# A change to a kernel

A Trainium2 kernel in Tile. Each change is traced through the code before it is run; then its result is given, and at the end why.

## The inputs

From the reference program:

~~~python
kernel_name = 'mk_decoder_preln_d1_seqx_r4_d495e4'
~~~

The reference program's inputs, by name, type and shape:

~~~text
x: float32 [2, 1024, 256]
ctx_1024: float32 [2, 154, 256]
fside_Bx16xSxS2_0: float32 [2, 16, 1024, 154]
mask_Bx16xSxS2_bk1: bool [2, 16, 1024, 154]
L0_attn_w_qkv: float32 [256, 768]
L0_attn_w_out: float32 [512, 256]
L0_attn_alpha: float32 [16]
L0_attn_beta: float32 [16]
L0_xattn_Wq: float32 [256, 1024]
L0_xattn_bq: float32 [1024]
L0_xattn_Wk: float32 [256, 1024]
L0_xattn_bk: float32 [1024]
L0_xattn_Wv: float32 [256, 1024]
L0_xattn_bv: float32 [1024]
L0_xattn_Wo: float32 [1024, 256]
L0_xattn_bo: float32 [256]
L0_ffn_gate_w: float32 [8, 256]
L0_ffn_gate_b: float32 [8]
L0_ffn_w1: float32 [8, 256, 352]
L0_ffn_b1: float32 [8, 352]
L0_ffn_w3: float32 [8, 256, 352]
L0_ffn_b3: float32 [8, 352]
L0_ffn_w2: float32 [8, 352, 256]
L0_ffn_b2: float32 [8, 256]
L0_ffn_sw1: float32 [256, 352]
L0_ffn_sb1: float32 [352]
L0_ffn_sw3: float32 [256, 352]
L0_ffn_sb3: float32 [352]
L0_ffn_sw2: float32 [352, 256]
L0_ffn_sb2: float32 [256]
~~~

## The kernel

This version passes the check below. Parts that the changes do not touch are left out, as marked.

~~~python
from contextlib import ExitStack
import concourse.bass as bass
import concourse.tile as tile
from concourse import mybir
from concourse.masks import make_identity
from concourse._compat import with_exitstack
F32 = mybir.dt.float32
U8 = mybir.dt.uint8
I32 = mybir.dt.int32
AF = mybir.ActivationFunctionType
ALU = mybir.AluOpType
AX = mybir.AxisListType
P = 128
BLK = 512
TPB = BLK // P
LN_EPS = 1e-5
DEN_EPS = 1e-6
MASKED = 2.0**64
FLOOR = 2.0**60
@with_exitstack
def tile_decoder_layer(
    ctx: ExitStack,
# ... lines 23 to 50 left out
):
    nc = tc.nc
    B, T, D = x.shape
    H, SK = fside.shape[1], fside.shape[3]
    E, _, HID = w1.shape
    DK = Wq.shape[1] // H
    ND = D // P
    NBB = T // BLK
    NBLK = B * NBB
    NO = Wq.shape[1] // P
    HG = 4
    KR = SK - P
    HP = 64
    NR = 2 * H
    HCH = [(c * P, min(P, HID - c * P)) for c in range((HID + P - 1) // P)]
    NHC = len(HCH)
    NTOK = B * T
    NB = 2 * NTOK // P + E - 1
    REG = NTOK + 1
    PSUM = bass.MemoryType.PSUM
    const = ctx.enter_context(tc.tile_pool(name="const", bufs=1))
    resid = ctx.enter_context(tc.tile_pool(name="resid", bufs=1))
    small = ctx.enter_context(tc.tile_pool(name="small", bufs=3))
    xnp = ctx.enter_context(tc.tile_pool(name="xn", bufs=2))
    rwp = ctx.enter_context(tc.tile_pool(name="rw", bufs=1))
    xctx = ExitStack()
    xconst = xctx.enter_context(tc.tile_pool(name="xconst", bufs=1))
    ps_mm = ctx.enter_context(tc.tile_pool(name="ps_mm", bufs=3, space=PSUM))
    ps_tp = ctx.enter_context(tc.tile_pool(name="ps_tp", bufs=1, space=PSUM))
    ps_sc = ctx.enter_context(tc.tile_pool(name="ps_sc", bufs=2, space=PSUM))
    turns = [-(10**6)]
    def mm_tile():
        turns[0] += 1
        if turns[0] > 0 and turns[0] % 4 == 0:
            return tp_tile()
        return ps_mm.tile([P, 512], F32, tag="mm", name="mm")
    def tp_tile():
        return ps_tp.tile([P, 512], F32, tag="tp", name="tp")
    def sc_tile():
        return ps_sc.tile([P, 2, 512], F32, tag="sc", name="sc")
    ident = const.tile([P, P], F32, tag="ident", name="ident")
    make_identity(nc, ident)
    xr = [resid.tile([P, TPB, D], F32, tag=f"xr{i}", name=f"xr{i}") for i in range(NBLK)]
    def load_x(blk, parts=1):
        b, r = divmod(blk, NBB)
        n = TPB // parts
        for i in range(parts):
            q0 = r * BLK + i * n * P
            nc.sync.dma_start(
                out=xr[blk][:, i * n : (i + 1) * n, :],
                in_=x[b, q0 : q0 + n * P, :].rearrange("(t p) d -> p t d", p=P),
            )
    load_x(0, 2)
    Wq_sb = xconst.tile([P, ND, NO * P], F32, tag="Wq", name="Wq_sb")
    bq_sb = const.tile([P, NO], F32, tag="bq", name="bq_sb")
    bk_sb = const.tile([P, NO], F32, tag="bk", name="bk_sb")
    bv_sb = const.tile([P, NO], F32, tag="bv", name="bv_sb")
    bo_bc = const.tile([P, D], F32, tag="bo", name="bo_bc")
    iota_f = const.tile([P, NB], F32, tag="iota_f", name="iota_f")
    part_f = const.tile([P, 1], F32, tag="part_f", name="part_f")
    U_sb = const.tile([P, P], F32, tag="U", name="U_sb")
    ones_sb = const.tile([P, P], F32, tag="ones", name="ones_sb")
    gT_sb = const.tile([P, ND, E], F32, tag="gT", name="gT_sb")
    gb_bc = const.tile([P, E], F32, tag="gb", name="gb_bc")
    b1_sb = const.tile([P, NHC, E + 1], F32, tag="b1", name="b1_sb")
    b3_sb = const.tile([P, NHC, E + 1], F32, tag="b3", name="b3_sb")
    kT = xconst.tile([P, NO, B * SK], F32, tag="kT", name="kT")
    v_sb = xconst.tile([P, B, H * DK], F32, tag="v", name="v_sb")
    vr_sb = xconst.tile([P, B, H * DK], F32, tag="vr", name="vr_sb")
# ... lines 120 to 125 left out
    keep = const.tile([P, E * TPB], F32, tag="keep", name="keep")
    keep2 = const.tile([P, E * 2], F32, tag="keep2", name="keep2")
# ... lines 128 to 130 left out
    part_i = const.tile([P, 1], I32, tag="part_i", name="part_i")
    nc.gpsimd.iota(part_i, pattern=[[0, 1]], base=0, channel_multiplier=1)
    nc.vector.tensor_copy(part_f, part_i)
    iota_i = const.tile([P, NB], I32, tag="iota_i", name="iota_i")
    nc.gpsimd.iota(iota_i, pattern=[[1, NB]], base=0, channel_multiplier=0)
    nc.vector.tensor_copy(iota_f, iota_i)
    tok2 = const.tile([P, NTOK // P], F32, tag="tok2", name="tok2")
# ... lines 138 to 142 left out
    halves = const.tile([P, E], F32, tag="halves", name="halves")
    nc.vector.tensor_scalar_mul(halves, iota_f[:, :E], 0.5)
    DX = D + 2
    x_tab = tc.dram_tile([E * REG, DX], F32, name="x_tab")
    y_tab = tc.dram_tile([2 * NTOK + P, D], F32, name="y_tab")
    half = const.tile([P, 1], F32, tag="half", name="half")
    nc.gpsimd.memset(half, -0.5)
    rank = const.tile([P, E], F32, tag="rank", name="rank")
    for e in range(E):
        nc.gpsimd.memset(rank[:, e : e + 1], float(E - e))
    def layernorm_early(blk, lnT):
        src = xr[blk]
        first = blk == 0
        st = small.tile([P, TPB, 6], F32, tag="st", name="st")
        mv = small.tile([P, TPB, 2], F32, tag="mv", name="mv")
        rstd = small.tile([P, TPB], F32, tag="rstd", name="rstd")
        nmr = small.tile([P, TPB], F32, tag="nmr", name="nmr")
# ... lines 160 to 170 left out
        xn = xnp.tile([P, TPB, DX], F32, tag="xn", name="xn")
# ... lines 172 to 194 left out
    def layernorm(blk, lnT, xn, t0=0, nt=TPB):
        src = xr[blk]
        tiles = range(t0, t0 + nt)
        st = small.tile([P, TPB, 6], F32, tag="st", name="st")
        mv = small.tile([P, TPB, 2], F32, tag="mv", name="mv")
# ... lines 200 to 204 left out
        rstd = small.tile([P, TPB], F32, tag="rstd", name="rstd")
        some = slice(t0, t0 + nt)
# ... lines 207 to 230 left out
    def ln_tiles(blk):
        return (
            resid.tile([P, ND, BLK], F32, tag=f"lnT{blk}", name=f"lnT{blk}"),
            xnp.tile([P, TPB, DX], F32, tag="xn", name="xn"),
        )
    def lnT_tile(blk):
        return resid.tile([P, ND, BLK], F32, tag=f"lnT{blk}", name=f"lnT{blk}")
    lnTq = {}
    kw = xctx.enter_context(tc.tile_pool(name="kw", bufs=1))
    bctx = ExitStack()
    def pool(name, bufs, **kw_):
        return bctx.enter_context(
            tc.tile_pool(name=name, bufs=bufs, reuse_waits="tile", **kw_)
        )
# ... lines 245 to 249 left out
    lp = linear.enter_context(tc.tile_pool(name="lp", bufs=2, side="right"))
    weights = ExitStack()
    wk = weights.enter_context(tc.tile_pool(name="wk", bufs=1, side="right"))
    ab = kw.tile([NR, 1], F32, tag="ab", name="ab")
    nc.sync.dma_start(out=ab, in_=alpha_beta)
    wqkv_sb = kw.tile([P, ND, 3 * D], F32, tag="wqkv", name="wqkv_sb")
    nc.sync.dma_start(out=wqkv_sb, in_=w_qkv.rearrange("(c p) o -> p c o", p=P))
    load_x(1)
    ctxT_sb = wk.tile([P, ND, B * SK], F32, tag="ctxT", name="ctxT_sb")
    nc.sync.dma_start(out=ctxT_sb, in_=ctxT.rearrange("(c p) k -> p c k", p=P))
    nc.sync.dma_start(out=bk_sb, in_=bk)
    Wk_sb = wk.tile([P, ND, NO * P], F32, tag="Wk", name="Wk_sb")
    nc.sync.dma_start(out=Wk_sb, in_=Wk.rearrange("(c p) o -> p c o", p=P))
    Wv_sb = wk.tile([P, ND, H * DK], F32, tag="Wv", name="Wv_sb")
    nc.sync.dma_start(out=Wv_sb, in_=Wv.rearrange("(c p) o -> p c o", p=P))
    wout_sb = kw.tile([P, 2 * ND, D], F32, tag="wout", name="wout_sb")
    nc.sync.dma_start(out=wout_sb, in_=w_out.rearrange("(c p) o -> p c o", p=P))
    for blk in range(2, NBLK):
# ... lines 268 to 277 left out
    HD = D // H
    NX = 2 * ND
    TG = P // NR
    TQ = BLK // TG
    sel = kw.tile([P, NX, NR], F32, tag="sel", name="sel")
    selT = kw.tile([P, NX * P], F32, tag="selT", name="selT")
    decay = kw.tile([P, NX], F32, tag="decay", name="decay")
    def rows_of(j):
        return slice(j * NR, (j + 1) * NR)
    def make_selT(j):
        st = selT[rows_of(j), :]
        nc.gpsimd.memset(st, 1.0)
        nc.gpsimd.affine_select(
            out=st, in_=st, compare_op=ALU.is_ge, fill=0.0, base=0,
            pattern=[[1, NX * P]], channel_multiplier=-HD,
        )
        nc.gpsimd.affine_select(
            out=st, in_=st, compare_op=ALU.is_ge, fill=0.0, base=HD - 1,
            pattern=[[-1, NX * P]], channel_multiplier=HD,
        )
    def make_sel():
        nc.gpsimd.memset(sel, 1.0)
        nc.gpsimd.affine_select(
            out=sel, in_=sel, compare_op=ALU.is_ge, fill=0.0, base=0,
            pattern=[[P, NX], [-HD, NR]], channel_multiplier=1,
        )
        nc.gpsimd.affine_select(
            out=sel, in_=sel, compare_op=ALU.is_ge, fill=0.0, base=HD - 1,
            pattern=[[-P, NX], [HD, NR]], channel_multiplier=-1,
        )
# ... lines 308 to 320 left out
    ctx2 = wk.tile([P, ND, B, KR], F32, tag="ctx2", name="ctx2")
    v2 = wk.tile([B * KR, H * DK], F32, tag="v2", name="v2")
    nbk = wk.tile([P, NO], F32, tag="nbk", name="nbk")
    def prepare_kv():
        for b in range(B):
            nc.gpsimd.tensor_copy(ctx2[:, :, b, :], ctxT_sb[:, :, b * SK + P : (b + 1) * SK])
        nc.gpsimd.memset(vr_sb, 0.0)
        nc.gpsimd.tensor_scalar(nbk, bk_sb, -1.0 / (MASKED * float(DK) ** 0.5), None, ALU.mult)
    def keys(o):
        ps = mm_tile()
        for c in range(ND):
            nc.tensor.matmul(
                ps[:, : B * SK], lhsT=Wk_sb[:, c, o * P : (o + 1) * P],
                rhs=ctxT_sb[:, c, :], start=(c == 0), stop=(c == ND - 1),
            )
        nc.scalar.activation(
            kT[:, o, :], ps[:, : B * SK], AF.Identity, bias=nbk[:, o : o + 1],
            scale=-1.0 / (MASKED * float(DK) ** 0.5),
        )
    def vals(b, n0):
        ps = mm_tile()
        for c in range(ND):
            nc.tensor.matmul(
                ps, lhsT=ctxT_sb[:, c, b * SK : b * SK + P],
                rhs=Wv_sb[:, c, n0 : n0 + 512],
                start=(c == 0), stop=(c == ND - 1),
            )
        nc.scalar.copy(v_sb[:, b, n0 : n0 + 512], ps)
# ... lines 349 to 366 left out
    def bias_rows():
        b_rows = wk.tile([E + 1, 2 * HID], F32, tag="brow", name="b_rows")
        for i, bt in enumerate((b1_sb, b3_sb)):
            tp = mm_tile()
            for c, (h0, hn) in enumerate(HCH):
                nc.tensor.transpose(
                    tp[: E + 1, h0 : h0 + hn], bt[:hn, c, :], ident[:hn, :hn]
                )
            nc.scalar.copy(b_rows[:, i * HID : (i + 1) * HID], tp[: E + 1, :HID])
        nc.sync.dma_start(out=b_tab, in_=b_rows)
    later = []
    mapped = []
    state = [
        lp.tile([P, 2, NX], F32, tag=f"state{b}", name=f"state{b}", bufs=1) for b in range(B)
    ]
    class Linear:
        def __init__(self, blk):
            self.blk = blk
            self.b, self.r = divmod(blk, NBB)
            self.k, self.q, self.rks = {}, {}, {}
        def begin(self):
            self.num = lp.tile([P, NX, BLK], F32, tag="num", name="num", bufs=1)
            self.rden = lp.tile([P, TQ], F32, tag="rden", name="rden", bufs=1)
        def project(self, o):
            ps = mm_tile()
            for c in range(ND):
                nc.tensor.matmul(
                    ps, lhsT=wqkv_sb[:, c, o * P : (o + 1) * P], rhs=lnTa[self.blk][:, c, :],
                    start=(c == 0), stop=(c == ND - 1),
                )
            return ps
        def make(self, what, c):
            dst = lp.tile([P, BLK], F32, tag=what, name=what)
            getattr(self, what)[c] = dst
            ps = self.project(c + (ND if what == "k" else 0))
            e = lp.tile([P, BLK], F32, tag="e", name="e")
            nc.scalar.activation(e, ps, AF.Exp)
            nc.scalar.activation(dst, ps, AF.Relu)
            mapped.append(
                lambda: nc.vector.scalar_tensor_tensor(dst, e, 1.0, dst, ALU.min, ALU.add)
            )
        def make_v(self, c):
            ps = self.project(2 * ND + c)
            k = self.k[c]
            later.append(lambda: nc.vector.tensor_tensor(k, ps, k, ALU.mult))
        def scan(self, kv, c, f, out, data):
            xi = f * ND + c
            at = state[self.b][:, kv, xi : xi + 1]
            nc.vector.tensor_tensor_scan(
                out, decay[:, xi : xi + 1].to_broadcast([P, BLK]), data,
                at if self.r else 0.0, ALU.mult, ALU.add,
            )
            if self.r < NBB - 1:
                nc.vector.tensor_copy(at, out[:, BLK - 1 :])
        def scan_k(self, c, f):
            self.rks[c, f] = lp.tile([P, BLK], F32, tag="rks", name="rks", bufs=4)
            self.scan(0, c, f, self.rks[c, f], self.k[c])
        def times_q(self, c, f):
            nc.vector.tensor_tensor(self.rks[c, f], self.rks[c, f], self.q[c], ALU.mult)
        def scan_kv(self, c, f):
            self.scan(1, c, f, self.num[:, f * ND + c, :], self.k[c])
        def num_q(self, c, f):
            n = self.num[:, f * ND + c, :]
            nc.vector.tensor_tensor(n, n, self.q[c], ALU.mult)
# ... lines 431 to 441 left out
            def take():
                nc.vector.tensor_scalar_max(self.rden, den[:, :TQ], DEN_EPS)
                nc.vector.reciprocal(self.rden, self.rden)
# ... lines 445 to 461 left out
        def result(self, t0):
            ps = mm_tile()
            po = ps.rearrange("p (t d) -> p t d", d=D)
            for i in range(2):
                at = (t0 + i) * P
                for xi in range(NX):
                    nc.tensor.matmul(
                        po[:, i, :], lhsT=self.num[:, xi, at : at + P],
                        rhs=wout_sb[:, xi, :], start=(xi == 0), stop=(xi == NX - 1),
                    )
            dst = xr[self.blk][:, t0 : t0 + 2, :]
            later.append(lambda: nc.vector.tensor_tensor(dst, po, dst, ALU.add))
# ... lines 474 to 512 left out
    def take_later():
        for take in mapped + later:
            take()
        mapped.clear()
        later.clear()
# ... lines 518 to 520 left out
    NT = NTOK // P
    book = rwp.tile([P, 3 * NT * E], F32, tag="book", name="book")
    hot = book[:, : 2 * NT * E].rearrange("p (i t e) -> p i t e", i=2, e=E)
    pos = book[:, 2 * NT * E :].rearrange("p (t e) -> p t e", e=E)
    zero = book[:, :DX]
    def add_bo(blk):
        nc.gpsimd.tensor_tensor(
            xr[blk], xr[blk], bo_bc.unsqueeze(1).to_broadcast([P, TPB, D]), ALU.add
        )
    def query_norm(blk):
        lnTq[blk] = lnT_tile(blk)
        yield from layernorm_early(blk, lnTq[blk])
        add_bo(blk)
# ... lines 534 to 539 left out
    with region:
        L = [Linear(blk) for blk in range(NBLK)]
# ... lines 542 to 608 left out
        xq = xnp.tile([P, TPB, DX], F32, tag="xn", name="xn")
# ... lines 610 to 626 left out
    HL = HID - (NHC - 1) * P
    O3, O2 = ND * HID, 2 * ND * HID
    WROW = O2 + NHC * D
# ... lines 630 to 644 left out
    def router(part, blk, lnT, xn, t0, nt):
        tiles = range(t0, t0 + nt)
# ... lines 647 to 653 left out
        lg3 = lg[:, : nt * E].rearrange("p (t e) -> p t e", e=E)
        def wide(ap):
            return ap.unsqueeze(2).to_broadcast([P, nt, E])
        def row(ap):
            return ap.unsqueeze(1).to_broadcast([P, nt, E])
        def both(ap):
            return ap.unsqueeze(1).to_broadcast([P, 2, nt, E])
        m = small.tile([P, nt], F32, tag=f"rm{nt}", name="rm")
        sc = small.tile([P, nt, E], F32, tag=f"rsc{nt}", name="rsc", bufs=2)
        bi = small.tile([P, nt, E], F32, tag=f"rbi{nt}", name="rbi", bufs=2)
        eq = small.tile([P, nt, E], F32, tag=f"req{nt}", name="req", bufs=2)
        m2 = small.tile([P, 2, nt], F32, tag=f"rm2{nt}", name="rm2")
        eq2 = small.tile([P, 2, nt, E], F32, tag=f"req2{nt}", name="req2", bufs=2)
# ... lines 667 to 676 left out
        some = slice(t0, t0 + nt)
# ... lines 678 to 688 left out
        ch = small.tile([P, E, nt], F32, tag=f"rc{nt}", name="rc", bufs=2)
        cc = small.tile([P, E, nt], F32, tag=f"rcc{nt}", name="rcc", bufs=2)
# ... lines 691 to 697 left out
        nc.vector.tensor_reduce(xn[:, some, D + 1], eq, AX.X, ALU.add)
        nc.gpsimd.tensor_copy(xn[:, some, D], tok2[:, ts])
        yield
        pp = mm_tile()
# ... lines 702 to 705 left out
        nc.tensor.matmul(
            pp[:, : nt * E], lhsT=ones_sb, rhs=cc.rearrange("p e t -> p (e t)"),
            start=False, stop=True,
        )
        pt = mm_tile()
        nc.tensor.matmul(pt[:, :E], lhsT=ones_sb, rhs=cc[:, :, nt - 1], start=True, stop=True)
        yield
        nc.vector.tensor_tensor(
            pos[:, ts, :], pp[:, : nt * E].rearrange("p (e t) -> p t e", e=E),
            row(carry[part]), ALU.add,
        )
        nc.vector.tensor_tensor(eq2, hot[:, :, ts, :], both(pos[:, ts, :]), ALU.mult)
        nc.vector.tensor_reduce(m2, eq2, AX.X, ALU.add)
        nc.vector.tensor_copy(slot[:, :, ts], m2)
        nc.vector.tensor_tensor(carry[part + 1], pt[:, :E], carry[part], ALU.add)
        yield
        for t in tiles:
            for i in range(2):
                at = blk * TPB + t
                nc.gpsimd.memset(gap_t, 0.0)
                put = nc.gpsimd.indirect_dma_start(
                    out=x_tab, in_=xn[:, t, :], in_offset=None,
                    out_offset=bass.IndirectOffsetOnAxis(ap=slot[:, i, at : at + 1], axis=0),
                ).ins
                for other in puts:
                    tc.declare_no_dep(put, other, reason="rows of x_tab are written once")
                puts.append(put)
            if t == t0:
                nc.vector.tensor_tensor(eq2, hot[:, :, ts, :], both(sc), ALU.mult)
                nc.vector.tensor_reduce(gate[:, :, ts], eq2, AX.X, ALU.add)
            yield
    puts = []
    gap_t = rwp.tile([P, 1], F32, tag="gap", name="gap_t")
    NT = NTOK // P
    gate = rwp.tile([P, 2, NT], F32, tag="gate", name="gate")
    slot = rwp.tile([P, 2, NT], I32, tag="slot", name="slot")
    carry = [rwp.tile([P, E], F32, tag=f"carry{i}", name=f"carry{i}") for i in range(NBLK + 2)]
    nc.vector.tensor_scalar(carry[0], iota_f[:, :E], float(REG), 1.0, ALU.mult, ALU.add)
    def shared_weights(pool):
        Ws = pool.tile([P, WROW], F32, tag="Ws", name="Ws_sb", bufs=1)
        load_expert(Ws, sw1, sw3, sw2, b2[E : E + 1, :])
        return Ws
    def store(blk, t):
        b, r = divmod(blk, NBB)
        q0 = r * BLK + t * P
        nc.sync.dma_start(out=out[b, q0 : q0 + P, :], in_=xr[blk][:, t, :])
    def shared_expert(blk, pool, Ws_sb, then=None):
        lnT = lnT3[blk][0]
        h_sb = pool.tile([P, NHC, BLK], F32, tag="h", name="h_sb")
        nc.gpsimd.memset(h_sb[HL : HL + 1, NHC - 1, :], 1.0)
        gated = []
        def gate_all():
            for to, of in gated:
                nc.scalar.activation(to, of, AF.Silu)
            gated.clear()
        for c, (h0, hn) in enumerate(HCH):
# ... lines 762 to 772 left out
            a = pool.tile([P, BLK], F32, tag="a", name="a", bufs=2)
# ... lines 774 to 779 left out
            )
            gated.append((h_sb[:hn, c, :], a[:hn, :]))
            if c == NHC - 1:
                gate_all()
# ... lines 784 to 799 left out
    lnT3 = [None] * NBLK
    NG = H // HG
    with bctx:
        ss = [pbz.tile([P, HG, SK], F32, tag=f"s{i}", name=f"s{i}") for i in range(5)]
        srs = [pbz.tile([P, 2, HP], F32, tag=f"sr{i}", name=f"sr{i}") for i in range(6)]
        for t_ in srs:
            nc.gpsimd.memset(t_, 0.0)
        class Group:
            def __init__(self, blk, g):
                self.blk, self.b, self.g = blk, blk // NBB, g
                self.qT, self.fs, self.mk = [], [], []
            def load(self, t):
                q0 = (self.blk % NBB) * BLK + t * P
                for tiles, name, src in ((self.fs, "fs", fside), (self.mk, "mk", mask)):
                    dst = pbf.tile([P, HG, SK], src.dtype, tag=name, name=name)
                    nc.sync.dma_start(
                        out=dst,
                        in_=src[
                            self.b, HG * self.g : HG * (self.g + 1), q0 : q0 + P, :
                        ].rearrange("h p k -> p h k"),
                    )
                    tiles.append(dst)
            def q_proj(self, pair):
                o = 2 * self.g + pair
# ... lines 824 to 829 left out
                def take():
                    qT = pbq.tile([P, BLK], F32, tag="qT", name="qT")
                    nc.scalar.activation(qT, ps, AF.Identity, bias=bq_sb[:, o : o + 1])
                    self.qT.append(qT)
                return take
            def turn(self, t, s, sr):
                if t == 0:
                    self.pT = pbp.tile([P, HG + 1, BLK], F32, tag="pT", name="pT")
# ... lines 838 to 853 left out
            def values(self):
# ... lines 855 to 873 left out
                def take(pair):
                    oT = pbo[0].tile([P, BLK], F32, tag="oT", name="oT")
                    o = 2 * self.g + pair
                    nc.scalar.activation(oT, pss[pair], AF.Identity, bias=bv_sb[:, o : o + 1])
                    oTs[self.blk].append(oT)
                return take
        def score(gr, t):
            sc = sc_tile()
            for pair in range(2):
                for par in range(2):
                    rows = slice(par * DK, (par + 1) * DK)
                    nc.tensor.matmul(
                        sc[:, par, pair * SK : (pair + 1) * SK],
                        lhsT=gr.qT[pair][rows, t * P : (t + 1) * P],
                        rhs=kT[rows, 2 * gr.g + pair, gr.b * SK : (gr.b + 1) * SK],
                        start=True, stop=True,
                    )
            return sc
        def weigh(gr, t, sc, s):
            begun = nc.vector.tensor_tensor(
                s[:, :, :SK].rearrange("p (pair par) k -> p par pair k", par=2),
                sc[:, :, : 2 * SK].rearrange("p par (pair k) -> p par pair k", pair=2),
                gr.fs[t].rearrange("p (pair par) k -> p par pair k", par=2),
                ALU.mult,
            ).ins
            turn_is.append(begun.name)
        def hide(gr, t, s):
            nm = small.tile([P, HG], F32, tag="nm", name="nm")
            for j in range(HG):
                nc.vector.tensor_tensor_reduce(
                    s[:, j, :], s[:, j, :], gr.mk[t][:, j, :], MASKED, FLOOR,
                    ALU.add, ALU.min, nm[:, j : j + 1],
                )
            return nm
        def power(s, nm):
            sums = small.tile([P, HG], F32, tag="sums", name="sums")
            for j in range(HG):
                nc.scalar.activation(
                    s[:, j, :SK], s[:, j, :SK], AF.Exp, bias=nm[:, j : j + 1], scale=-1.0,
                    accum_out=sums[:, j : j + 1],
                )
            return sums
        def divide(s, sr, sums):
            nc.vector.reciprocal(sums, sums)
            nc.gpsimd.tensor_tensor(
                s[:, :, :P], s[:, :, :P], sums.unsqueeze(2).to_broadcast([P, HG, P]), ALU.mult
            )
            nc.gpsimd.tensor_tensor(
                sr[:, :, : 2 * KR].rearrange("p a (h k) -> p a h k", h=2),
                s[:, :, P:SK].rearrange("p (a h) k -> p a h k", a=2),
                sums.rearrange("p (a h) -> p a h", a=2).unsqueeze(3).to_broadcast([P, 2, 2, KR]),
                ALU.mult,
            )
        def project_out(blk, t):
            ps = mm_tile()
            for o in range(NO):
                nc.tensor.matmul(
                    ps[:, :D], lhsT=oTs[blk][o][:, t * P : (t + 1) * P], rhs=Wo_sb[0][:, o, :],
                    start=(o == 0), stop=(o == NO - 1),
                )
            def take():
                dst = xr[blk][:, t, :]
                nc.vector.tensor_tensor(dst, ps[:, :D], dst, ALU.add)
            return take
        parts = [(blk, 0, TPB) for blk in range(NBLK - 1)]
        parts += [(NBLK - 1, 0, 2), (NBLK - 1, 2, 2)]
        def finish(part):
            blk, t0, nt = parts[part]
            if t0 == 0:
                lnT3[blk] = ln_tiles(blk)
            yield from layernorm(blk, *lnT3[blk], t0, nt)
            yield from router(part, blk, *lnT3[blk], t0, nt)
        oTs = [[] for _ in range(NBLK)]
        groups = [Group(blk, g) for blk in range(NBLK) for g in range(NG)]
        steps = [(gr, t) for gr in groups for t in range(TPB)]
        N = len(steps)
        LEAD = 4
        for gr, t in steps[:LEAD]:
            gr.load(t)
        sc, sums = {}, {}
        behind = []
        open_ = []
        side = []
        def linear_rest():
            for blk in range(1, NBLK):
                yield from second if blk == 1 else L[blk].pieces()
                if blk == NBLK - 1:
                    yield
                    take_later()
                    linear.close()
                yield from query_norm(blk)
        pbo, Wo_sb = [], []
        def rest_of_kv():
# ... lines 967 to 979 left out
            pbw = bctx.enter_context(tc.tile_pool(name="pbw", bufs=1))
            Wo_sb.append(pbw.tile([P, NO, D], F32, tag="Wo", name="Wo_sb"))
            nc.sync.dma_start(out=Wo_sb[0], in_=Wo.rearrange("(c p) o -> p c o", p=P))
        def other_norms():
            for blk in range(2, NBLK):
                yield from ln[blk]
        ZR = 4
        def clear_table():
# ... lines 988 to 994 left out
            for dst, src in with_zeros:
                fill = nc.sync.dma_start(out=dst, in_=src).ins
                tc.add_manual_dep(
# ... lines 998 to 1005 left out
        def ahead():
            side[:] = [p for p in side if next(p, side) is not side]
        def on(pieces, how_many=99):
            for _ in range(how_many):
                next(pieces, None)
# ... lines 1011 to 1017 left out
        with region:
# ... lines 1019 to 1021 left out
            for n in range(N + 6):
# ... lines 1023 to 1050 left out
                if t == 3 and 0 < i <= len(groups):
                    gv = groups[i - 1]
                    take = gv.values()
                    take(0)
                    behind.append(lambda take=take: take(1))
                    if gv.g == NG - 1:
                        open_ += [(gv.blk, u) for u in range(TPB)]
                ahead()
                if n == N - TPB:
                    hb = ctx.enter_context(tc.tile_pool(name="hb", bufs=2, side="right"))
                    Ws_sb = shared_weights(hb)
                    dense = [
                        shared_expert(blk, hb, Ws_sb, store if blk >= 2 else None)
                        for blk in range(NBLK)
                    ]
                if N <= n < N + NHC:
                    on(dense[0], 1)
                elif n >= N:
                    ahead()
# ... lines 1070 to 1073 left out
            for take in behind:
                take()
            while side:
                ahead()
            def project_out_of(blk, u):
                project_out(blk, u)()
                yield
            turns[0] = 0
            late = [finish(NBLK - 1), finish(NBLK)]
            wo = (None for of in open_ for _ in project_out_of(*of))
            for which, pieces in (
                (wo, 1), (late[0], 1), (wo, 1), (late[0], 3), (wo, 1),
                (late[0], 1), (late[1], 1), (late[0], 1), (late[1], 1), (late[0], 3),
                (dense[1], 1), (late[1], 2), (dense[1], 1), (late[1], 1), (late[0], 1),
                (late[1], 2), (late[0], 2), (late[1], 2), (dense[1], 1), (dense[0], 1),
                (late[1], 1), (late[0], 1), (late[1], 3),
                (dense[0], 1), (dense[1], 2), (dense[2], 1),
            ):
                on(which, pieces)
    xctx.close()
    wpool = ctx.enter_context(tc.tile_pool(name="wf", bufs=1))
    W_sb = wpool.tile([P, E, WROW], F32, tag="W", name="W_sb")
    for e in range(E):
        load_expert(W_sb[:, e, :], w1[e], w3[e], w2[e], b2[e : e + 1, :])
    b13 = wpool.tile([P, E, 2 * HID], F32, tag="b13", name="b13")
# ... lines 1099 to 1102 left out
    tab = ctx.enter_context(tc.tile_pool(name="tab", bufs=1))
    mpool = ctx.enter_context(tc.tile_pool(name="moe", bufs=3))
    def tab_tile(shape, name, dtype=F32):
        return tab.tile(shape, dtype, tag=name, name=name)
    first = carry[0]
    cnt = tab_tile([P, E], "cnt")
    nc.vector.tensor_tensor(cnt, carry[NBLK + 1], first, ALU.subtract)
    steps = tab_tile([P, E, NT], "steps")
    nc.vector.tensor_scalar_mul(steps[:, 0, :], iota_f[:, :NT], float(P))
    more = tab_tile([P, E, NT], "more")
    nc.vector.tensor_tensor(
        more, cnt.unsqueeze(2).to_broadcast([P, E, NT]),
        steps[:, 0, :].unsqueeze(1).to_broadcast([P, E, NT]), ALU.is_gt,
    )
    nblk = tab_tile([P, E], "nblk")
    nc.vector.tensor_reduce(nblk, more, AX.X, ALU.add)
    bend = tab_tile([P, E], "bend")
    nc.vector.tensor_tensor_scan(
        bend, ones_sb[:, :E], nblk, 0.0, ALU.mult, ALU.add
    )
    bbeg = tab_tile([P, E], "bbeg")
    nc.vector.tensor_tensor(bbeg, bend, nblk, ALU.subtract)
    past = tab_tile([P, NB, E - 1], "past")
    nc.vector.tensor_tensor(
        past, iota_f.unsqueeze(2).to_broadcast([P, NB, E - 1]),
        bend[:, : E - 1].unsqueeze(1).to_broadcast([P, NB, E - 1]), ALU.is_ge,
    )
    eidx = tab_tile([P, NB], "eidx")
    nc.vector.tensor_reduce(eidx, past, AX.X, ALU.add)
    eidx_i = tab_tile([P, NB], "eidx_i", I32)
    nc.vector.tensor_copy(eidx_i, eidx)
    def of_block(val, name):
        d = tab_tile([P, E - 1], name + "d")
        nc.vector.tensor_tensor(d, val[:, 1:], val[:, : E - 1], ALU.subtract)
        pr = tab_tile([P, NB, E - 1], "ofb")
        nc.vector.tensor_tensor(
            pr, past, d.unsqueeze(1).to_broadcast([P, NB, E - 1]), ALU.mult
        )
        r = tab_tile([P, NB], name)
        nc.vector.tensor_reduce(r, pr, AX.X, ALU.add)
        nc.vector.tensor_tensor(r, r, val[:, 0:1].to_broadcast([P, NB]), ALU.add)
        return r
    shift = tab_tile([P, E], "shift")
    nc.vector.scalar_tensor_tensor(shift, bbeg, -float(P), first, ALU.mult, ALU.add)
    rows_f = of_block(shift, "rows")
    nc.vector.scalar_tensor_tensor(rows_f, iota_f, float(P), rows_f, ALU.mult, ALU.add)
    nc.vector.tensor_tensor(rows_f, rows_f, part_f.to_broadcast([P, NB]), ALU.add)
    last = tab_tile([P, E], "last")
    nc.vector.tensor_scalar_add(last, carry[NBLK + 1], -1.0)
    last_f = of_block(last, "lastb")
    beyond = tab_tile([P, NB], "beyond")
    nc.vector.tensor_tensor(beyond, rows_f, last_f, ALU.is_gt)
    nc.vector.tensor_tensor(rows_f, rows_f, last_f, ALU.min)
    rows = tab_tile([P, NB], "rows_i", I32)
    nc.vector.tensor_copy(rows, rows_f)
    away = tab_tile([P, 1], "away")
    nc.vector.tensor_scalar_add(away, part_f, float(2 * NTOK))
    nc.vector.tensor_scalar_mul(beyond, beyond, float(4 * NTOK))
    HW_ = NHC * P
    hs = [tab_tile([P, HW_], f"hs{i}") for i in range(4)]
    for t_ in hs:
        nc.gpsimd.memset(t_[:, HID:], 0.0)
        nc.gpsimd.memset(t_[:, HID : HID + 1], 1.0)
    class Slots:
        def __init__(self, i):
            self.i = i
        def fetch(self):
            i = self.i
            self.xb = mpool.tile([P, DX], F32, tag="xb", name="xb", bufs=6)
            get = nc.gpsimd.indirect_dma_start(
                out=self.xb, out_offset=None, in_=x_tab,
                in_offset=bass.IndirectOffsetOnAxis(ap=rows[:, i : i + 1], axis=0),
            ).ins
            for put in puts:
                tc.add_manual_dep(
                    get, put.name,
                    mybir.DependencyInfo(
                        mybir.DependencyClass.Sync, mybir.DependencyReason.DATA
                    ),
                    reason="any row of x_tab",
                )
        def turn_in(self):
# ... lines 1185 to 1196 left out
            self.xT = mpool.tile([P, ND, P], F32, tag="xT", name="xT")
            nc.scalar.copy(self.xT.rearrange("p c q -> p (c q)"), tp[:, : ND * P])
        def up(self):
# ... lines 1200 to 1209 left out
            self.a = a = mpool.tile([P, 2, HID], F32, tag="ea", name="ea", bufs=2)
# ... lines 1211 to 1215 left out
        def gate_up(self):
            self.h = hs[self.i % len(hs)]
            nc.scalar.activation(self.h[:, :HID], self.a[:, 0, :], AF.Silu)
        def turn_hidden(self):
# ... lines 1220 to 1225 left out
            self.hT = mpool.tile([P, NHC, P], F32, tag="hT", name="hT", bufs=2)
            nc.vector.tensor_copy(self.hT.rearrange("p c q -> p (c q)"), tp[:, :HW_])
            to_f = mpool.tile([P, 1], F32, tag="to_f", name="to_f")
# ... lines 1229 to 1231 left out
            )
            nc.vector.tensor_tensor(to_f, to_f, beyond[:, i : i + 1], ALU.add)
            self.to = mpool.tile([P, 1], I32, tag="to", name="to")
            nc.vector.tensor_tensor(self.to, to_f, away, ALU.min)
        def down(self):
            po = mm_tile()
            for c, (h0, hn) in enumerate(HCH):
                kn = hn + 1 if c == NHC - 1 else hn
                nc.tensor.matmul(
                    po[:, :D], lhsT=self.hT[:kn, c, :],
                    rhs=W_sb[
                        :kn, bass.ds(self.ev, 1), O2 + c * D : O2 + (c + 1) * D
                    ].rearrange("p a d -> p (a d)"),
                    start=(c == 0), stop=(c == NHC - 1),
                )
            y = mpool.tile([P, D], F32, tag="y", name="y", bufs=2)
            nc.scalar.copy(y, po[:, :D])
            nc.gpsimd.indirect_dma_start(
                out=y_tab, in_=y, in_offset=None,
                out_offset=bass.IndirectOffsetOnAxis(ap=self.to[:, 0:1], axis=0),
            )
    num = tab_tile([P, 2, NT, E], "num")
    nc.vector.tensor_tensor(
        num, hot,
        iota_f[:, :E].unsqueeze(1).unsqueeze(1).to_broadcast([P, 2, NT, E]), ALU.mult,
    )
    who = tab_tile([P, 2, NT], "who")
    nc.vector.tensor_reduce(who, num, AX.X, ALU.add)
    swap = tab_tile([P, 2, NT], "swap")
    nc.vector.tensor_tensor(swap[:, 0], who[:, 0], who[:, 1], ALU.is_gt)
    nc.vector.tensor_scalar(swap[:, 1], swap[:, 0], -1.0, 1.0, ALU.mult, ALU.add)
    by = tab_tile([P, 2, NT], "by")
    other = tab_tile([P, NT], "other")
    for i in range(2):
        nc.vector.tensor_tensor(by[:, i], gate[:, 0], swap[:, 1 - i], ALU.mult)
        nc.vector.tensor_tensor(other, gate[:, 1], swap[:, i], ALU.mult)
        nc.vector.tensor_tensor(by[:, i], by[:, i], other, ALU.add)
    def combine():
        tiles = [(blk, t) for blk in (2, 3, 0, 1) for t in range(TPB)]
        yts = {}
        for blk, t in tiles:
            at = blk * TPB + t
            yt = yts[blk, t] = W_sb[:, at // 2, (at % 2) * 2 * D : (at % 2 + 1) * 2 * D].rearrange(
                "p (i d) -> p i d", i=2
            )
            nc.sync.dma_start(
                out=yt,
                in_=y_tab[2 * P * at : 2 * P * (at + 1), :].rearrange("(p i) d -> p i d", i=2),
            )
        for blk, t in tiles:
            at = blk * TPB + t
            for i in range(2):
                nc.vector.scalar_tensor_tensor(
                    xr[blk][:, t, :], yts[blk, t][:, i, :], by[:, i, at : at + 1],
                    xr[blk][:, t, :], ALU.mult, ALU.add,
                )
            if blk < 2:
                store(blk, t)
            yield
    back = combine()
    ENGINES = {
        mybir.EngineType.PE, mybir.EngineType.DVE,
        mybir.EngineType.Activation, mybir.EngineType.Pool,
    }
    def routed(blocks, fill=None):
        n = len(blocks)
        for k in blocks[:3]:
            k.fetch()
        for k in blocks[:2]:
            k.turn_in()
        for i in range(n + 2):
            if i + 3 < n:
                blocks[i + 3].fetch()
            if i >= 2:
                blocks[i - 2].turn_hidden()
            if i < n:
                blocks[i].up()
            if i + 2 < n:
                blocks[i + 2].turn_in()
            if i < n:
                blocks[i].gate_up()
            elif fill:
                next(fill)
            if i >= 2:
                blocks[i - 2].down()
    NF = NB - (E - 1) // 2
    ends_i = tab_tile([P, 1], "ends_i", I32)
    nc.vector.tensor_copy(ends_i, bend[:, E - 1 :])
    used = nc.values_load(
        ends_i[0:1, 0:1], engines=list(ENGINES), min_val=0, max_val=NB,
        skip_runtime_bounds_check_because="a sum of counts of blocks",
    )
    with tc.manual_schedule(engines=ENGINES):
        routed([Slots(i) for i in range(NF)], dense[2])
    with tc.If(used > NF):
        with tc.manual_schedule(engines=ENGINES):
            routed([Slots(i) for i in range(NF, NB)])
    with tc.manual_schedule(engines=ENGINES):
        for blk, some in zip((3, 2, 3, 3, 2, 3, 3), (2, 3, 2, 3, 3, 2, 1)):
            next(dense[blk])
            on(back, some)
def _arrays(i):
    import numpy as np
    a = {n: np.asarray(v) for n, v in i.items()}
    D = a["x"].shape[2]
    def cols(v):
        return v.reshape(-1, 128).T
    def shared(name):
        v = a["L0_ffn_" + name]
        return np.concatenate([v, a["L0_ffn_s" + name][None]])
    return [
        ("x", a["x"]),
        ("ctxT", a["ctx_1024"].reshape(-1, D).T),
        ("fside", a["fside_Bx16xSxS2_0"]),
        ("mask", a["mask_Bx16xSxS2_bk1"]),
        ("w_qkv", a["L0_attn_w_qkv"]),
        ("w_out", a["L0_attn_w_out"]),
        ("alpha_beta", np.concatenate([a["L0_attn_alpha"], a["L0_attn_beta"]])[:, None]),
        ("Wq", a["L0_xattn_Wq"]),
        ("bq", cols(a["L0_xattn_bq"])),
        ("Wk", a["L0_xattn_Wk"]),
        ("bk", cols(a["L0_xattn_bk"])),
        ("Wv", a["L0_xattn_Wv"]),
        ("bv", a["L0_xattn_bv"]),
        ("Wo", a["L0_xattn_Wo"]),
        ("bo", a["L0_xattn_bo"]),
        ("gate_wT", a["L0_ffn_gate_w"].T),
        ("gate_b", a["L0_ffn_gate_b"]),
        ("w1", a["L0_ffn_w1"]),
        ("b1", shared("b1").T),
        ("w3", a["L0_ffn_w3"]),
        ("b3", shared("b3").T),
        ("w2", a["L0_ffn_w2"]),
        ("b2", shared("b2")),
        ("sw1", a["L0_ffn_sw1"]),
        ("sw3", a["L0_ffn_sw3"]),
        ("sw2", a["L0_ffn_sw2"]),
    ]
def kernel(**inputs):
# ... lines 1371 to 1375 left out
    for name, v in _arrays(inputs):
        v = np.ascontiguousarray(v)
        arrays[f"in_{name}"] = v
        args.append(
            nc.dram_tensor(f"in_{name}", v.shape, mybir.dt.from_np(v.dtype), kind="ExternalInput").ap()
        )
    shape = tuple(np.shape(inputs["x"]))
    args.append(nc.dram_tensor("out", shape, F32, kind="ExternalOutput").ap())
# ... lines 1384 to 1388 left out
~~~

## The check

Each version is built for the chip and then run in the instruction-level simulator with its race detector on. The run must end, and the outputs must be finite and agree with the reference within bounds. A version can fail by a data race, a semaphore race, a deadlock, NaN or inf, wrong values, a read of memory that it has not written, or a refusal by the build. The simulator fills memory that was never written with NaN and refuses most reads of bytes that still belong to an earlier tile. Tile gives a tile its slot at its first write; tiles of one tag take their slots in the order in which the code first writes them, while other ready work may be reordered; a deadlock over slots is found when the kernel is built.

## Change 1, to the kernel above

~~~diff
--- before.py
+++ after.py
@@ -719,22 +719,29 @@
         nc.vector.tensor_copy(slot[:, :, ts], m2)
         nc.vector.tensor_tensor(carry[part + 1], pt[:, :E], carry[part], ALU.add)
         yield
+        def scatter(t, i):
+            at = blk * TPB + t
+            nc.gpsimd.memset(gap_t, 0.0)
+            put = nc.gpsimd.indirect_dma_start(
+                out=x_tab, in_=xn[:, t, :], in_offset=None,
+                out_offset=bass.IndirectOffsetOnAxis(ap=slot[:, i, at : at + 1], axis=0),
+            ).ins
+            for other in puts:
+                tc.declare_no_dep(put, other, reason="rows of x_tab are written once")
+            puts.append(put)
         for t in tiles:
             for i in range(2):
-                at = blk * TPB + t
-                nc.gpsimd.memset(gap_t, 0.0)
-                put = nc.gpsimd.indirect_dma_start(
-                    out=x_tab, in_=xn[:, t, :], in_offset=None,
-                    out_offset=bass.IndirectOffsetOnAxis(ap=slot[:, i, at : at + 1], axis=0),
-                ).ins
-                for other in puts:
-                    tc.declare_no_dep(put, other, reason="rows of x_tab are written once")
-                puts.append(put)
+                scatters.append(lambda t=t, i=i: scatter(t, i))
             if t == t0:
                 nc.vector.tensor_tensor(eq2, hot[:, :, ts, :], both(sc), ALU.mult)
                 nc.vector.tensor_reduce(gate[:, :, ts], eq2, AX.X, ALU.add)
             yield
     puts = []
+    scatters = []
+    def put_rows(how_many=99):
+        for go in scatters[:how_many]:
+            go()
+        del scatters[:how_many]
     gap_t = rwp.tile([P, 1], F32, tag="gap", name="gap_t")
     NT = NTOK // P
     gate = rwp.tile([P, 2, NT], F32, tag="gate", name="gate")
@@ -797,6 +804,68 @@
                 then(blk, t)
             if t % 2 == 1:
                 yield
+    def block_table(pool):
+        def tab_tile(shape, name, dtype=F32):
+            return pool.tile(shape, dtype, tag=name, name=name)
+        first = carry[0]
+        cnt = tab_tile([P, E], "cnt")
+        nc.vector.tensor_tensor(cnt, carry[NBLK + 1], first, ALU.subtract)
+        steps = tab_tile([P, E, NT], "steps")
+        nc.vector.tensor_scalar_mul(steps[:, 0, :], iota_f[:, :NT], float(P))
+        more = tab_tile([P, E, NT], "ofb")
+        nc.vector.tensor_tensor(
+            more, cnt.unsqueeze(2).to_broadcast([P, E, NT]),
+            steps[:, 0, :].unsqueeze(1).to_broadcast([P, E, NT]), ALU.is_gt,
+        )
+        nblk = tab_tile([P, E], "nblk")
+        nc.vector.tensor_reduce(nblk, more, AX.X, ALU.add)
+        bend = tab_tile([P, E], "bend")
+        nc.vector.tensor_tensor_scan(
+            bend, ones_sb[:, :E], nblk, 0.0, ALU.mult, ALU.add
+        )
+        bbeg = tab_tile([P, E], "bbeg")
+        nc.vector.tensor_tensor(bbeg, bend, nblk, ALU.subtract)
+        past = tab_tile([P, NB, E - 1], "past")
+        nc.vector.tensor_tensor(
+            past, iota_f.unsqueeze(2).to_broadcast([P, NB, E - 1]),
+            bend[:, : E - 1].unsqueeze(1).to_broadcast([P, NB, E - 1]), ALU.is_ge,
+        )
+        eidx = tab_tile([P, NB], "eidx")
+        nc.vector.tensor_reduce(eidx, past, AX.X, ALU.add)
+        eidx_i = tab_tile([P, NB], "eidx_i", I32)
+        nc.vector.tensor_copy(eidx_i, eidx)
+        def of_block(val, name):
+            d = tab_tile([P, E - 1], name + "d")
+            nc.vector.tensor_tensor(d, val[:, 1:], val[:, : E - 1], ALU.subtract)
+            pr = tab_tile([P, NB, E - 1], "ofb")
+            nc.vector.tensor_tensor(
+                pr, past, d.unsqueeze(1).to_broadcast([P, NB, E - 1]), ALU.mult
+            )
+            r = tab_tile([P, NB], name)
+            nc.vector.tensor_reduce(r, pr, AX.X, ALU.add)
+            nc.vector.tensor_tensor(r, r, val[:, 0:1].to_broadcast([P, NB]), ALU.add)
+            return r
+        shift = tab_tile([P, E], "shift")
+        nc.vector.scalar_tensor_tensor(shift, bbeg, -float(P), first, ALU.mult, ALU.add)
+        rows_f = of_block(shift, "rows")
+        nc.vector.scalar_tensor_tensor(rows_f, iota_f, float(P), rows_f, ALU.mult, ALU.add)
+        nc.vector.tensor_tensor(rows_f, rows_f, part_f.to_broadcast([P, NB]), ALU.add)
+        last = tab_tile([P, E], "last")
+        nc.vector.tensor_scalar_add(last, carry[NBLK + 1], -1.0)
+        last_f = of_block(last, "lastb")
+        beyond = tab_tile([P, NB], "beyond")
+        nc.vector.tensor_tensor(beyond, rows_f, last_f, ALU.is_gt)
+        nc.vector.tensor_tensor(rows_f, rows_f, last_f, ALU.min)
+        rows = tab_tile([P, NB], "rows_i", I32)
+        nc.vector.tensor_copy(rows, rows_f)
+        away = tab_tile([P, 1], "away")
+        nc.vector.tensor_scalar_add(away, part_f, float(2 * NTOK))
+        nc.vector.tensor_scalar_mul(beyond, beyond, float(4 * NTOK))
+        ends_i = tab_tile([P, 1], "ends_i", I32)
+        nc.vector.tensor_copy(ends_i, bend[:, E - 1 :])
+        of_blocks.extend((rows, eidx, eidx_i, beyond, away, ends_i))
+        yield
+    of_blocks = []
     lnT3 = [None] * NBLK
     NG = H // HG
     with bctx:
@@ -1071,6 +1140,8 @@
                     sums[n] = power(s, nm)
                 if n - 1 in sums:
                     divide(ss[(n - 1) % len(ss)], srs[(n - 1) % len(srs)], sums.pop(n - 1))
+                if n < N:
+                    put_rows()
             for take in behind:
                 take()
             while side:
@@ -1081,15 +1152,20 @@
             turns[0] = 0
             late = [finish(NBLK - 1), finish(NBLK)]
             wo = (None for of in open_ for _ in project_out_of(*of))
+            put_rows(6)
+            on(wo, 1)
+            on(late[0], 1)
+            tabs = ctx.enter_context(tc.tile_pool(name="tabs", bufs=1, side="right"))
             for which, pieces in (
-                (wo, 1), (late[0], 1), (wo, 1), (late[0], 3), (wo, 1),
+                (late[0], 1), (wo, 1), (late[0], 2), (wo, 1),
                 (late[0], 1), (late[1], 1), (late[0], 1), (late[1], 1), (late[0], 3),
                 (dense[1], 1), (late[1], 2), (dense[1], 1), (late[1], 1), (late[0], 1),
                 (late[1], 2), (late[0], 2), (late[1], 2), (dense[1], 1), (dense[0], 1),
-                (late[1], 1), (late[0], 1), (late[1], 3),
-                (dense[0], 1), (dense[1], 2), (dense[2], 1),
+                (late[1], 1), (late[0], 1), (late[1], 1), (block_table(tabs), 1), (late[1], 2),
+                (dense[0], 1), (dense[1], 2),
             ):
                 on(which, pieces)
+                put_rows()
     xctx.close()
     wpool = ctx.enter_context(tc.tile_pool(name="wf", bufs=1))
     W_sb = wpool.tile([P, E, WROW], F32, tag="W", name="W_sb")
@@ -1104,60 +1180,7 @@
     mpool = ctx.enter_context(tc.tile_pool(name="moe", bufs=3))
     def tab_tile(shape, name, dtype=F32):
         return tab.tile(shape, dtype, tag=name, name=name)
-    first = carry[0]
-    cnt = tab_tile([P, E], "cnt")
-    nc.vector.tensor_tensor(cnt, carry[NBLK + 1], first, ALU.subtract)
-    steps = tab_tile([P, E, NT], "steps")
-    nc.vector.tensor_scalar_mul(steps[:, 0, :], iota_f[:, :NT], float(P))
-    more = tab_tile([P, E, NT], "more")
-    nc.vector.tensor_tensor(
-        more, cnt.unsqueeze(2).to_broadcast([P, E, NT]),
-        steps[:, 0, :].unsqueeze(1).to_broadcast([P, E, NT]), ALU.is_gt,
-    )
-    nblk = tab_tile([P, E], "nblk")
-    nc.vector.tensor_reduce(nblk, more, AX.X, ALU.add)
-    bend = tab_tile([P, E], "bend")
-    nc.vector.tensor_tensor_scan(
-        bend, ones_sb[:, :E], nblk, 0.0, ALU.mult, ALU.add
-    )
-    bbeg = tab_tile([P, E], "bbeg")
-    nc.vector.tensor_tensor(bbeg, bend, nblk, ALU.subtract)
-    past = tab_tile([P, NB, E - 1], "past")
-    nc.vector.tensor_tensor(
-        past, iota_f.unsqueeze(2).to_broadcast([P, NB, E - 1]),
-        bend[:, : E - 1].unsqueeze(1).to_broadcast([P, NB, E - 1]), ALU.is_ge,
-    )
-    eidx = tab_tile([P, NB], "eidx")
-    nc.vector.tensor_reduce(eidx, past, AX.X, ALU.add)
-    eidx_i = tab_tile([P, NB], "eidx_i", I32)
-    nc.vector.tensor_copy(eidx_i, eidx)
-    def of_block(val, name):
-        d = tab_tile([P, E - 1], name + "d")
-        nc.vector.tensor_tensor(d, val[:, 1:], val[:, : E - 1], ALU.subtract)
-        pr = tab_tile([P, NB, E - 1], "ofb")
-        nc.vector.tensor_tensor(
-            pr, past, d.unsqueeze(1).to_broadcast([P, NB, E - 1]), ALU.mult
-        )
-        r = tab_tile([P, NB], name)
-        nc.vector.tensor_reduce(r, pr, AX.X, ALU.add)
-        nc.vector.tensor_tensor(r, r, val[:, 0:1].to_broadcast([P, NB]), ALU.add)
-        return r
-    shift = tab_tile([P, E], "shift")
-    nc.vector.scalar_tensor_tensor(shift, bbeg, -float(P), first, ALU.mult, ALU.add)
-    rows_f = of_block(shift, "rows")
-    nc.vector.scalar_tensor_tensor(rows_f, iota_f, float(P), rows_f, ALU.mult, ALU.add)
-    nc.vector.tensor_tensor(rows_f, rows_f, part_f.to_broadcast([P, NB]), ALU.add)
-    last = tab_tile([P, E], "last")
-    nc.vector.tensor_scalar_add(last, carry[NBLK + 1], -1.0)
-    last_f = of_block(last, "lastb")
-    beyond = tab_tile([P, NB], "beyond")
-    nc.vector.tensor_tensor(beyond, rows_f, last_f, ALU.is_gt)
-    nc.vector.tensor_tensor(rows_f, rows_f, last_f, ALU.min)
-    rows = tab_tile([P, NB], "rows_i", I32)
-    nc.vector.tensor_copy(rows, rows_f)
-    away = tab_tile([P, 1], "away")
-    nc.vector.tensor_scalar_add(away, part_f, float(2 * NTOK))
-    nc.vector.tensor_scalar_mul(beyond, beyond, float(4 * NTOK))
+    rows, eidx, eidx_i, beyond, away, ends_i = of_blocks
     HW_ = NHC * P
     hs = [tab_tile([P, HW_], f"hs{i}") for i in range(4)]
     for t_ in hs:
@@ -1250,22 +1273,23 @@
                 out=y_tab, in_=y, in_offset=None,
                 out_offset=bass.IndirectOffsetOnAxis(ap=self.to[:, 0:1], axis=0),
             )
-    num = tab_tile([P, 2, NT, E], "num")
-    nc.vector.tensor_tensor(
-        num, hot,
-        iota_f[:, :E].unsqueeze(1).unsqueeze(1).to_broadcast([P, 2, NT, E]), ALU.mult,
-    )
-    who = tab_tile([P, 2, NT], "who")
-    nc.vector.tensor_reduce(who, num, AX.X, ALU.add)
-    swap = tab_tile([P, 2, NT], "swap")
-    nc.vector.tensor_tensor(swap[:, 0], who[:, 0], who[:, 1], ALU.is_gt)
-    nc.vector.tensor_scalar(swap[:, 1], swap[:, 0], -1.0, 1.0, ALU.mult, ALU.add)
     by = tab_tile([P, 2, NT], "by")
-    other = tab_tile([P, NT], "other")
-    for i in range(2):
-        nc.vector.tensor_tensor(by[:, i], gate[:, 0], swap[:, 1 - i], ALU.mult)
-        nc.vector.tensor_tensor(other, gate[:, 1], swap[:, i], ALU.mult)
-        nc.vector.tensor_tensor(by[:, i], by[:, i], other, ALU.add)
+    def weigh_rows():
+        num = tab_tile([P, 2, NT, E], "num")
+        nc.vector.tensor_tensor(
+            num, hot,
+            iota_f[:, :E].unsqueeze(1).unsqueeze(1).to_broadcast([P, 2, NT, E]), ALU.mult,
+        )
+        who = tab_tile([P, 2, NT], "who")
+        nc.vector.tensor_reduce(who, num, AX.X, ALU.add)
+        swap = tab_tile([P, 2, NT], "swap")
+        nc.vector.tensor_tensor(swap[:, 0], who[:, 0], who[:, 1], ALU.is_gt)
+        nc.vector.tensor_scalar(swap[:, 1], swap[:, 0], -1.0, 1.0, ALU.mult, ALU.add)
+        other = tab_tile([P, NT], "other")
+        for i in range(2):
+            nc.vector.tensor_tensor(by[:, i], gate[:, 0], swap[:, 1 - i], ALU.mult)
+            nc.vector.tensor_tensor(other, gate[:, 1], swap[:, i], ALU.mult)
+            nc.vector.tensor_tensor(by[:, i], by[:, i], other, ALU.add)
     def combine():
         tiles = [(blk, t) for blk in (2, 3, 0, 1) for t in range(TPB)]
         yts = {}
@@ -1314,9 +1338,9 @@
                 next(fill)
             if i >= 2:
                 blocks[i - 2].down()
+            if fill and i == 4:
+                weigh_rows()
     NF = NB - (E - 1) // 2
-    ends_i = tab_tile([P, 1], "ends_i", I32)
-    nc.vector.tensor_copy(ends_i, bend[:, E - 1 :])
     used = nc.values_load(
         ends_i[0:1, 0:1], engines=list(ENGINES), min_val=0, max_val=NB,
         skip_runtime_bounds_check_because="a sum of counts of blocks",
@@ -1327,7 +1351,7 @@
         with tc.manual_schedule(engines=ENGINES):
             routed([Slots(i) for i in range(NF, NB)])
     with tc.manual_schedule(engines=ENGINES):
-        for blk, some in zip((3, 2, 3, 3, 2, 3, 3), (2, 3, 2, 3, 3, 2, 1)):
+        for blk, some in zip((3, 3, 2, 2, 3, 2, 3, 3), (0, 2, 2, 3, 3, 3, 3, 0)):
             next(dense[blk])
             on(back, some)
 def _arrays(i):
~~~

### Trace

1. The diff, hunk by hunk.
 - `router`: the scatter to `x_tab` becomes `scatter(t, i)`, queued in `scatters`; `put_rows` emits it. Touches `xn`, `slot`, `gap_t`, `puts`.
 - `block_table(pool)`: the table arithmetic as a generator in a given pool; `more` now has tag `ofb`; six tiles go out through `of_blocks`.
 - Main loop: `put_rows()` after each step with `n < N`.
 - Tail: `put_rows(6)`, `on(wo, 1)`, `on(late[0], 1)`, a right-side pool `tabs`, a new order, `(dense[2], 1)` dropped, `put_rows()` after each entry.
 - After the region: the old arithmetic is replaced by an unpacking.
 - `weigh_rows`: the `by` arithmetic runs in `routed` at `i == 4`. The `ends_i` lines are removed.
 - Last loop: new `zip` lists.

2. Are all rows put before they are fetched? The last part has `nt` = 2, so its loop queues 4 scatters in two pieces. `(late[1], 2)` is followed by `put_rows()`, which emits everything queued, and two dense entries follow with nothing new. `fetch` loops over `for put in puts` later, so it finds every put and adds a Sync dependency. The closure binds `t=t, i=i`; `blk` and `xn` belong to the right router call.

3. Does `put_rows(6)` leave a reader of a replaced `xn`? The tag has `bufs=2`. Part 2 (4 tiles) queues 8 scatters; those produced at `n >= N` may all be waiting, so 2 can remain. `on(late[0], 1)` then runs `ln_tiles(3)` and takes one new `xn`. Part 2 keeps its own slot and the new tile uses the other, last held by part 1, whose scatters come in steps with `n < N` if that part ends there; the starting line of `finish` is left out. The remaining 2 come at the first `put_rows()` in the list. Part 4 reuses part 3's tile (`if t0 == 0`), on other values of `t`. The slots suffice.

4. Are deferred operands overwritten? `slot[:, :, ts]` of another part covers other columns, and `xn[:, t, :]` is written once per tile. `gap_t` is written only by GpSimd and read by no printed line. Nothing stale is read.

5. Is `carry[NBLK + 1]` ready for `block_table`? Pieces of `late[1]` in the old list: 1+1+2+1+2+2+1+3 = 13. New: 1+1+2+1+2+2+1+1 = 11, then the table, then 2. The last two pieces are the two trips of `for t in tiles` if 13 is the full count; then piece 11 holds `carry[part + 1]` with `part` = 4. Should the generator be shorter, the carry only comes earlier. `late[0]` sums to 1+1+2+1+1+3+1+2+1 = 13, as before, and finishes before piece 11 of `late[1]`.

6. Does the moved piece of `late[0]` outrun `wo`? Old order: wo, late0×1, wo, late0×3, wo. New: wo, late0×2, wo, late0×2, wo. Part 3 covers tiles 0 and 1. The passing code starts it after one `wo`; three pieces remain in all, so if those are tiles 1, 2 and 3, both of its tiles are written. Each `project_out_of` consumes its PSUM tile at once, so no PSUM tile is held across it.

7. Names and operands in `block_table`. `more` and both `pr` share `ofb`: `more` is read by the `nblk` reduction before `pr` is written, and Tile's dependency tracking orders the single slot. VectorE reads only SBUF operands here. `of_blocks` is filled in the order in which it is unpacked, before the generator's `yield`, and the entry runs it once. `ends_i` is written there before `values_load`. Whether left-out lines of `Slots` use another table name cannot be checked.

8. Space. `tabs` adds about 4 KiB per partition inside the region (`past` and `ofb` dominate), and takes a little more than that from `tab` later. The total depends on left-out pools, so no sum is formed. The pool is opened above `hb` on the right and stays in `ctx`, so nesting holds.

9. `weigh_rows`: `fill` is given only in the first `routed`, and `NF` exceeds 4 since 32 blocks come from tokens alone. `by` is written before `combine` reads it. `hot` and `gate` are complete.

10. Piece counts of the dense generators. Old `dense[2]`: 1 + 2 fills + 2 = 5. New: 2 fills + 3 = 5. `dense[3]`: 5 both times. `back`: 2+3+2+3+3+2+1 = 16, new 0+2+2+3+3+3+3+0 = 16. Five pieces fit three chunks and two store pieces.

11. Do stores follow the routed sums? `combine` takes block 2 first, then 3. New trips: 3 (1), back 0; 3 (2), back 2; 2 (3), back 4; 2 (4) stores tiles 0 and 1, needing 2; back 7; 3 (3), back 10; 2 (5) needs 4; back 13; 3 (4) needs 6; back 16; 3 (5) needs 8. Each store comes after its sums.

12. Does the new interleaving overfill `a` (`bufs=2`) or `h`? `h` needs two, for `dense[2]` and `dense[3]`; blocks 0 and 1 are finished. For `a`, the old order had all chunks of `dense[2]` done before `dense[3]` began; now chunks 0 and 1 of block 2 come first, then two of block 3, then the last of block 2. If `gate_all` ran only at `c == NHC - 1`, block 2 would hold both slots while block 3 needs them, and the ScalarE order could close a cycle. With three chunks and two slots, a flush in the left-out lines of the loop is plausible; then block 2 holds one slot and block 3 cycles through the other. The printed lines do not decide this.

13. Forecast. Counts, carries, scatters and stores come out consistent. The riskiest new access is the deferred scatter's read of `xn`, closed by the `put_rows()` calls and two slots. The open doubt is a deadlock over `a`, with space second; neither follows from the printed lines. The version is expected to pass.

Verdict before the run: it passes the check (chance of passing: 64 in 100).

### Result

The version deadlocked.

~~~text
DeadlockException: Deadlock detected!
Tile a_6099 (needed by I-6100, InstActivation from kernel.py::781) is waiting for a slot of tag 'a' (without tag= or offset=, a tile's tag is its name) of pool 'hb' (bufs=2); all of that tag's slots are held by a_5919, a_5947.
Tile sc_6132 (needed by I-6133, InstMatmult from kernel.py::776) is waiting for a slot of tag 'sc' (without tag= or offset=, a tile's tag is its name) of pool 'ps_sc' (bufs=2); all of that tag's slots are held by sc_6094, sc_6102.
If the tiles on a line above must be live at the same time, raise bufs= for their tag or give some of them another tag.
  line 1408, in kernel: with tile.TileContext(nc) as tc:
~~~

## Trying a fix

Step 12 found it: a_5919 and a_5947 are, by the code's order, chunks 0 and 1 of `dense[2]`, and a_6099 is `dense[3]`'s first; sc_6132 only waits behind it. The new `zip` order set it off; `dense[2]`'s last chunk, which flushes, must precede `dense[3]`.

~~~diff
--- before.py
+++ after.py
@@ -1352,5 +1352,5 @@
             routed([Slots(i) for i in range(NF, NB)])
     with tc.manual_schedule(engines=ENGINES):
-        for blk, some in zip((3, 3, 2, 2, 3, 2, 3, 3), (0, 2, 2, 3, 3, 3, 3, 0)):
+        for blk, some in zip((2, 3, 3, 2, 3, 2, 3, 3), (0, 2, 2, 3, 3, 3, 3, 0)):
             next(dense[blk])
             on(back, some)
~~~

Block 2's third chunk now runs first, and its `gate_all` frees both slots before `dense[3]` takes them. Both generators keep their piece counts, and `back` still gives 16. Block 2's stores have 4 and 10 sums before them and need 2 and 4; block 3's have 13 and 16 and need 6 and 8. A flush before the third `a` likely stands in left-out lines. A race hidden by the deadlock remains the main risk. Chance of passing: 86 in 100.

The patched version passed the check.

The pass confirms that running block 2's third chunk first removes the deadlock; the patched version was not run on a chip. It cures the fault and gives up two chunks of block 3 ahead of that third chunk. The forecast's flush before the third `a` is a guess at left-out lines. The cause's "must precede `dense[3]`" is too strong: the message also offers "raise bufs= for their tag".

## Why change 1 failed

A slot of `a` is free again only after `gate_all()` has read the tile, so a generator paused between two chunks can hold both slots, and another that shares the tag cannot start. The rule comes from `bufs=2` and the `gated` list. The wait could not be met here because the reads that free block 2's slots stand after block 3's write to `a` in the code, and the last loop runs under `tc.manual_schedule`, whose `ENGINES` include ScalarE. Before the change, one piece in the region and two fills finished the chunks of `dense[2]` before `dense[3]` began.

On a chip. The build stops while the instructions are being ordered, so no program exists and nothing reaches a chip.

The trace in hindsight. Step 12 went wrong. It described the cycle, "block 2 would hold both slots while block 3 needs them", then set it aside because "a flush in the left-out lines of the loop is plausible; then block 2 holds one slot". That assumed a release between chunks 0 and 1, or straight after chunk 1, which no printed line gives.

The one printed flush is at the last chunk. Three chunks on two slots do suggest some earlier flush, but one at the start of the third chunk suffices, and it leaves both slots held across the `yield` after chunk 1. The earlier order did not begin `dense[3]` in that gap; the change did, and the patched version again does not.

Step 10 only counted pieces, and step 11 only the order of stores; neither followed slots over the same list. Step 13 named the doubt first, but forecast a pass.

To carry over. When a change reorders pieces of generators that share a tag, list after each piece which tiles are still held across its `yield`, and check that the next piece's first write finds a slot released by work already issued. An assumed unseen release does not close such a count. Where Tile may reorder the work, a later read of a held tile that is ready can still run first and free the slot, so there a missing earlier release is a warning and not yet a deadlock.
